# A change to a kernel

A Trainium2 kernel in raw Bass. Each change is traced through the code before it is run; then its result is given, and at the end why.

## The inputs

From the reference program:

~~~python
kernel_name = 'mk_perceiver_d1_seqx_r4_239a18'
~~~

The reference program's inputs, by name, type and shape:

~~~text
x: float32 [16, 64, 1024]
ctx_4096: float32 [16, 1024, 1024]
L0_xattn_x1_scale: float32 [1]
L0_xattn_x1_zp: float32 [1]
L0_xattn_x2_scale: float32 [1]
L0_xattn_x2_zp: float32 [1]
L0_attn_qkv_w: float32 [1024, 3072]
L0_attn_qkv_b: float32 [3072]
L0_attn_out_w: float32 [1024, 1024]
L0_attn_out_b: float32 [1024]
L0_ffn_W: float32 [1024, 1024]
L0_ffn_bias: float32 [1024]
L0_ffn_A: float32 [16, 16, 1024]
L0_ffn_Bf: float32 [16, 1024, 16]
L0_ffn_coeffs: float32 [16]
L0_ffn_scales: float32 [16]
~~~

## The kernel

This version passes the check below. Parts that the changes do not touch are left out, as marked.

~~~python
from contextlib import ExitStack
import numpy as np
import concourse.bass as bass
from concourse import mybir
P = 128
BATCH, SEQ, DM = 16, 64, 1024
CTX = 1024
HEADS, DH = 32, 32
HALF = DH // 2
PAIRS = BATCH // 2
KC = DM // P
NT = 512
RANK = 256
CHUNKS = 2 * CTX // P
GROUPS = 4
HPG = HEADS // GROUPS
EPS = 1e-5
MASK_SEL, MASK_VAL = 51.0, -1304.0
QMAX = 255.0
QMID = 128.0
XSC, WSC, CSC = 64.0, 64.0, 16.0
CODE_BASE = 1024.0
CODE_PAIR = 9.473556003354462e+21
RAW, RING = 2, 6
# ... lines 25 to 30 stand in the diff
ACT = mybir.ActivationFunctionType
AX = mybir.AxisListType
C_ID, C_COS, C_SIN, C_SCAL, C_END = 0, 128, 160, 192, 196
H_ID, H_SEL, H_MASK, H_END = 0, 128, 256, 320
def build(nc, x, ctx_in, consts, consts16, scal, qkv_w, out_w, bias_rows, out_bias, ffn_wt, ffn_bias, lora_a, lora_b, lora_w, out):
    x_pair = x.rearrange("(i b) t d -> i (b t) d", b=2)
    out_pair = out.rearrange("(i b) t d -> i (b t) d", b=2)
    ctx_v = ctx_in.rearrange("(i b) (c p) n -> i b c p n", b=2, p=P)
    x2_dram = nc.dram_tensor("x2_scratch", (PAIRS, P, DM), F32, kind="Internal").ap()
    es = ExitStack()
    with es:
        def sb(name, shape, dt):
            return es.enter_context(nc.sbuf_tensor(name, shape, dt))
        def sem(name):
            return es.enter_context(nc.semaphore(name))
        wq = sb("wq", [P, 2, KC, 3 * DM], F16)
        wo = sb("wo", [P, 2, KC, DM], F16)
        wq_h, wq_l = wq[:, 0, :, :], wq[:, 1, :, :]
        wo_h, wo_l = wo[:, 0, :, :], wo[:, 1, :, :]
        xa = sb("xa", [P, DM], F32)
        xb = sb("xb", [P, DM], F32)
        lnt = sb("lnt", [P, DM], F32)
        q1t = sb("q1t", [P, KC, 2, 2, SEQ], F16)
        xn_h = sb("xn_h", [P, KC, P], F16)
        xn_l = sb("xn_l", [P, KC, P], F16)
        raw = sb("raw", [P, RAW, DM], F32)
        code = sb("code", [P, RING, DM], F16)
        rope = sb("rope", [P, 4, NT], F32)
        at = sb("at", [P, 5 * DM], F32)
        cst = sb("cst", [P, C_END], F32)
        c16 = sb("c16", [P, H_END], F16)
        bias_t = sb("bias_t", [P, 2, NT], F16)
# ... lines 63 to 70 left out
        qc = sb("qc", [P, 6], F32)
# ... lines 72 to 87 left out
        uses = [len(range(n, CHUNKS, 3)) for n in range(3)]
# ... lines 89 to 92 left out
        cosb = cst[:, C_COS:C_COS + DH].unsqueeze(1).to_broadcast([P, NT // DH, DH])
        sin_lo = cst[:, C_SIN:C_SIN + HALF].unsqueeze(1).to_broadcast([P, NT // DH, HALF])
        sin_hi = cst[:, C_SIN + HALF:C_SIN + DH].unsqueeze(1).to_broadcast([P, NT // DH, HALF])
        ident16 = c16[:, H_ID:H_ID + P]
        row_of = c16[:, H_SEL:H_SEL + P]
        mask_rows = c16[:, H_MASK:H_MASK + SEQ].unsqueeze(1).to_broadcast([P, HPG, SEQ])
# ... lines 99 to 108 left out
        wt_early = raw[:, :, :].rearrange("p r (h n) -> p (r h) n", n=NT)
# ... lines 110 to 119 left out
        D = [es.enter_context(nc.psum_tensor(f"dense{n}", [P, NT], F32)) for n in range(2)]
        T = [es.enter_context(nc.psum_tensor(f"turn{n}", [P, NT], F32)) for n in range(2)]
        S = [es.enter_context(nc.psum_tensor(f"score{n}", [P, NT], F32)) for n in range(2)]
        XX = es.enter_context(nc.psum_tensor("cross", [P, 2 * NT], F32))
        X = [XX[:, n * NT:(n + 1) * NT] for n in range(2)]
        s_scal = sem("s_scal")
        s_cst = sem("s_cst")
        s_c16 = sem("s_c16")
        s_ones = sem("s_ones")
        s_orow = sem("s_orow")
        s_ospread = sem("s_ospread")
        s_outb = sem("s_outb")
        s_brow = sem("s_brow")
        s_bset = sem("s_bset")
        s_bhi = sem("s_bhi")
        s_blo = sem("s_blo")
        s_x0 = sem("s_x0")
        s_x = sem("s_x")
        s_x1 = sem("s_x1")
        s_xs = sem("s_xs")
        s_slot = [sem(f"s_slot{n}") for n in range(3)]
        s_ctx0 = [sem(f"s_ctx0_{n}") for n in range(CHUNKS)]
        s_w = [sem(f"s_w{n}") for n in range(W_ALL)]
        s_fill = sem("s_fill")
        s_whi = sem("s_whi")
        s_wlo = sem("s_wlo")
        s_dv = sem("s_dv")
        s_qc = sem("s_qc")
        s_a = sem("s_a")
        s_xn = sem("s_xn")
        s_xnhalf = sem("s_xnhalf")
        s_at = sem("s_at")
        s_ah = sem("s_ah")
        s_xt = sem("s_xt")
        s_xh = sem("s_xh")
        s_xl = sem("s_xl")
# ... lines 156 to 161 stand in the diff
        s_rt = sem("s_rt")
        s_qr = sem("s_qr")
        s_qkt = sem("s_qkt")
        s_qke = sem("s_qke")
        s_v = sem("s_v")
        s_sc = sem("s_sc")
        s_sub = sem("s_sub")
        s_exp = sem("s_exp")
        s_p = sem("s_p")
        s_pt = sem("s_pt")
        s_pte = sem("s_pte")
        s_pv = sem("s_pv")
        s_ch = sem("s_ch")
        s_cl = sem("s_cl")
        s_out = sem("s_out")
        s_o = sem("s_o")
        s_st = sem("s_st")
        s_lora = [sem(f"s_lora{n}") for n in range(4)]
        s_lw = sem("s_lw")
        s_lws = sem("s_lws")
        s_lhi = sem("s_lhi")
        s_llo = sem("s_llo")
        s_wt = [sem(f"s_wt{n}") for n in range(5)]
        s_fb = sem("s_fb")
        s_wf = sem("s_wf")
        s_wsum = sem("s_wsum")
        s_wfh = sem("s_wfh")
        s_wfl = sem("s_wfl")
        s_x2 = [sem(f"s_x2{n}") for n in range(2)]
        s_n3 = sem("s_n3")
# ... lines 192 to 201 left out
        def x_rows(i):
            return xa if isinstance(i, int) and i == 0 else xb
        def above(value):
            return not isinstance(value, int) or value > 0
        qkt_slot = [0, 2, 1, 3]
        def order(i):
            return (0, 1, 2, 3, 4, 5) if isinstance(i, int) and i == 0 else (0, 2, 1, 3, 4, 5)
        def merge_unit(u):
            return u % KC, slice(u // KC * NT, (u // KC + 1) * NT)
        def wt_unit(u):
            k, cols = merge_unit(u)
            if u < 4:
                return wt_early[:, u, :]
            return wt_lnt[:, u - 4, :] if u < 6 else wt[:, k, cols]
# ... lines 216 to 226 left out
        def chunk0_stage(c):
            return o_stage[c] if c < KC else k_stage[c - KC]
# ... lines 229 to 231 left out
            return slots[c if c < 3 else (c - 7) % 3].rearrange("p (a n) -> p a n", a=2)
        def weight_parts(j):
            kc, col = j % KC, j // KC
            both = wq[:, :, kc, col * DM:(col + 1) * DM] if col < 3 else wo[:, :, kc, :]
            return [both[:, n, :].rearrange("p (a n) -> p a n", a=2) for n in range(2)]
        @block.scalar
        def _(act):
            act.dma_start(cst[:, C_SCAL:C_END], scal).then_inc(s_scal, 16)
            act.dma_start(c16[:, :], consts16).then_inc(s_c16, 16)
            act.dma_start(cst[:, 0:C_SCAL], consts).then_inc(s_cst, 16)
            def bias_high():
                act.wait_ge(s_brow, 48)
                act.activation(bias_t[:, :, :].rearrange("p a n -> p (a n)"), bias_stage, ACT.Copy, scale=WSC).then_inc(s_bhi, 1)
            def bias_spread():
                act.wait_ge(s_ospread, 2)
                for n in range(2):
                    act.activation(outb[:, n * NT:(n + 1) * NT], S[n][:, :], ACT.Copy).then_inc(s_outb, 1)
            def weight_hi(j):
                act.wait_ge(s_w[j], 16)
                if 2 * KC <= j < W_QKV:
                    act.wait_ge(s_wlo, j - 2 * KC + 1)
                elif j > W_QKV:
                    act.wait_ge(s_out, 2)
                    act.wait_ge(s_wlo, j)
                act.activation(weight_parts(j)[0], staged(j), ACT.Copy, scale=WSC).then_inc(s_whi, 1)
            def quantise(i, c):
                if isinstance(i, int) and i == 0:
                    src = chunk0_stage(c)
                    act.wait_ge(s_ctx0[c], 16)
                else:
                    n = c % 3
                    src = slots[n].rearrange("p (a n) -> p a n", a=2)
                    if isinstance(i, int) and i == 1:
                        src = chunk1_stage(c)
                        act.wait_ge(s_ctx0[c], 32)
                    else:
                        act.wait_ge(s_slot[n], 16 * (uses[n] * (i - 2) + c // 3 + 1))
                taken = CHUNKS * i + c - (CHUNKS % RING - 1 if c < CHUNKS % RING else RING - 1)
                if above(taken):
                    act.wait_ge(s_cmm, taken)
                low_bytes = code[:, c % RING, :].bitcast(U8T).rearrange("p (a n b) -> p a n b", a=2, b=2)[:, :, :, 0]
                if isinstance(i, int) and i == 0 and c == CHUNKS - 1:
                    low_bytes, src = low_bytes[:, 0, :], src[:, 0, :]
                act.activation(low_bytes, src, ACT.Identity, scale=qc[:, 1:2], bias=z2).then_inc(s_u8, 1)
            def x_high(i, e):
                act.wait_ge(s_xt, 2 * i + e + 1)
                act.activation(xn_h[:, 4 * e:4 * e + 4, :].rearrange("p k t -> p (k t)"), T[e][:, :],
                               ACT.Copy).then_inc(s_xh, 1)
            def a_high(i, e):
                act.wait_ge(s_at, 2 * i + e + 1)
                act.activation(q1t[:, 4 * e:4 * e + 4, :, 0, :],
                               T[e][:, :].rearrange("p (k b t) -> p k b t", k=4, b=2), ACT.Copy).then_inc(s_ah, 1)
            def qk_evac(i, j):
                act.wait_ge(s_qkt, 4 * i + j + 1)
                if j == 0 and not (isinstance(i, int) and i in (0, PAIRS - 1)):
                    act.wait_ge(s_xs, i + 2)
                act.activation(qkt[:, qkt_slot[order(i)[j]], :], T[j % 2][:, :], ACT.Copy).then_inc(s_qke, 1)
            def v_evac(i, n):
                act.wait_ge(s_qkv, 6 * i + 5 + n)
                act.activation(vv[:, n * NT:(n + 1) * NT], D[n][:, :], ACT.Copy, scale=1.0 / (XSC * WSC)).then_inc(s_v, 1)
            def exponent(i, g):
                act.wait_ge(s_sub, 4 * i + g + 1)
                act.activation(pr[:, g % 2, :], pr[:, g % 2, :], ACT.Exp).then_inc(s_exp, 1)
            def p_evac(i, g):
                act.wait_ge(s_pt, 4 * i + g + 1)
                if above(2 * i + g // 2):
                    act.wait_ge(s_pv, 2 * i + g // 2)
                act.activation(pt[:, g % 2, :], T[g % 2][:, :], ACT.Copy).then_inc(s_pte, 1)
            def c_high(i, half):
                act.wait_ge(s_pv, 2 * i + half + 1)
                ms, cols = slice(4 * half, 4 * half + 4), slice(half * NT // 2, (half + 1) * NT // 2)
                for b in range(2):
                    act.activation(c_h[:, ms, b * SEQ:(b + 1) * SEQ], S[b][:, cols].rearrange("p (m t) -> p m t", t=SEQ),
                                   ACT.Copy, scale=CSC).then_inc(s_ch, 1)
            def c_whole(half):
                act.wait_ge(s_pv, half + 1)
                ms, cols = slice(4 * half, 4 * half + 4), slice(half * NT // 2, (half + 1) * NT // 2)
                for b in range(2):
                    act.activation(c_full[:, ms, b * SEQ:(b + 1) * SEQ], S[b][:, cols].rearrange("p (m t) -> p m t", t=SEQ),
                                   ACT.Copy, scale=CSC * WSC).then_inc(s_cl, 1)
            def lora_high(n):
                act.wait_ge(s_lora[n], 16)
                if n == 0:
                    act.wait_ge(s_cmm, CHUNKS * PAIRS)
# ... lines 316 to 319 left out
            def merged_high(u):
                k, cols = merge_unit(u)
# ... lines 322 to 324 left out
                act.activation(wf_h[:, k, cols], wt_unit(u), ACT.Copy, scale=WSC).then_inc(s_wfh, 1)
# ... lines 326 to 444 left out
            bias_high()
            for c in range(4, 7):
                quantise(0, c)
            bias_spread()
            for c in range(7, CHUNKS):
                quantise(0, c)
            a_high(1, 0)
            a_high(1, 1)
            for j in range(6):
                weight_hi(j)
            x_high(0, 0)
            x_high(0, 1)
            first_pair()
            next_pair(1, True, True)
            with act.Fori(2, PAIRS - 2) as i:
                next_pair(i, True)
            next_pair(PAIRS - 2, False)
            last_pair(PAIRS - 1)
            def y_high(t, s):
                for e in range(2):
                    act.wait_ge(s_yt, 2 * t + e + 1)
                    act.activation(yn_h[s][:, 4 * e:4 * e + 4, :].rearrange("p k t -> p (k t)"), T[e][:, :],
                                   ACT.Copy).then_inc(s_yh, 1)
            y_high(0, 0)
            for u in range(8, 2 * KC):
                merged_high(u)
            y_high(1, 1)
            with act.Fori(1, PAIRS // 2) as j:
                for s in range(2):
                    y_high(2 * j + s, s)
# ... lines 475 to 480 stand in the diff
                n = c % 3
                if isinstance(i, int) and i == 1:
                    if c == 2:
                        sp.wait_ge(s_xt, 2)
                    elif 3 <= c < 7:
                        sp.wait_ge(s_wlo, c + 10)
                    elif 7 <= c < 10:
                        sp.wait_ge(s_u8, CHUNKS + c - 6)
                    elif c >= 10:
                        sp.wait_ge(s_u8, CHUNKS + c - 2)
                    sp.dma_start(chunk1_stage(c), ctx_v[i, c // KC, c % KC, :, :].rearrange("p (a n) -> p a n", a=2)).then_inc(s_ctx0[c], 16)
                    return
                if c == 2:
                    sp.wait_ge(s_xt, 2 * i)
                elif c >= 3:
                    sp.wait_ge(s_u8, CHUNKS * i + c - 2)
                else:
                    sp.wait_ge(s_u8, CHUNKS * i - (0 if c == 0 else 2))
                sp.dma_start(slots[n], ctx_v[i, c // KC, c % KC, :, :]).then_inc(s_slot[n], 16)
            def load_weight(j):
                if KC <= j < 2 * KC:
                    sp.wait_ge(s_u8, j - KC + 1)
                elif j == 2 * KC:
                    sp.wait_ge(s_at, 4)
                elif 2 * KC + 4 <= j < W_QKV:
                    sp.wait_ge(s_wlo, j - 11)
                elif W_QKV <= j < W_QKV + 3:
                    sp.wait_ge(s_wlo, j - 2)
                elif W_QKV + 3 <= j < W_ALL - 1:
                    sp.wait_ge(s_u8, j - 7)
# ... lines 511 to 515 left out
            def store_x2(i):
                sp.wait_ge(s_o, 2 * (i + 1))
                sp.dma_start(x2_dram[i, :, :], xa[:, :]).then_inc(s_st, 16)
# ... lines 519 to 522 left out
            for c in range(4, CHUNKS):
# ... lines 524 to 532 left out
            for c in range(12, CHUNKS):
# ... lines 534 to 538 left out
            def next_set(i, more):
# ... lines 540 to 542 left out
                for c in range(5, CHUNKS):
# ... lines 544 to 550 left out
            sp.wait_ge(s_u8, CHUNKS * PAIRS)
            wt_v = ffn_wt.rearrange("(k p) n -> p k n", p=P)
            def load_wt(n):
                ks = (slice(0, 4), slice(4, 6), slice(6, 8), slice(0, 4), slice(4, 8))[n]
                cols = slice(0, NT) if n < 3 else slice(NT, DM)
                sp.dma_start((wt_early, wt_lnt)[n] if n < 2 else wt[:, ks, cols], wt_v[:, ks, cols]).then_inc(s_wt[n], 16)
# ... lines 557 to 559 left out
            sp.wait_ge(s_cmm, CHUNKS * PAIRS)
# ... lines 561 to 578 left out
            def store(t, s):
                for n in range(2):
                    sp.wait_ge(s_res, 2 * t + n + 1)
                    cols = slice(n * NT, (n + 1) * NT)
                    sp.dma_start(out_pair[t, :, cols], yo[s][:, cols]).then_inc(s_end[s], 16)
# ... lines 584 to 593 left out
        def _(pool):
# ... lines 595 to 613 left out
        def _(dve):
            links = {"base": 0, "n": 0}
            def link(ins):
                links["n"] += 1
                ins.then_inc(s_dv, 1)
                dve.wait_ge(s_dv, links["base"] + links["n"])
            def mean_rstd(src, scale, mv=mv, nw=nw):
                dve.bn_stats(st[:, 0, :], src[:, 0:NT])
                link(dve.bn_stats(st[:, 1, :], src[:, NT:DM]))
                dve.memset(nw[:, 3:4], 0.0)
                link(dve.bn_aggr(mv[:, :], st[:, :, :].rearrange("p a b -> p (a b)")))
                h, y, t = nw[:, 1:2], nw[:, 0:1], nw[:, 2:3]
                link(dve.tensor_scalar(h, mv[:, 1:2], EPS, 0.5 / (scale * scale), ALU.add, ALU.mult))
                link(dve.tensor_scalar(t.bitcast(I32), h.bitcast(I32), 1, None, ALU.logical_shift_right))
                link(dve.tensor_scalar(y.bitcast(I32), t.bitcast(I32), -1.0, float(NEG_RSQRT_MAGIC), ALU.mult, ALU.add))
                for n in range(3):
                    link(dve.tensor_scalar(t, h, y, y, ALU.mult, ALU.mult))
                    link(dve.scalar_tensor_tensor(y, t, 1.5, y, ALU.subtract, ALU.mult))
            def row_stats(i, src):
                if isinstance(i, int) and i == 0:
                    dve.wait_ge(s_x0, 16)
                elif isinstance(i, int) and i == 1:
                    dve.wait_ge(s_x1, 16)
                else:
                    dve.wait_ge(s_x, 16 * (i - 1))
                mean_rstd(src, 1.0)
                a, b = ab[:, 0:1], ab[:, 1:2]
                link(dve.tensor_scalar(a, nw[:, 0:1], qc[:, 0:1], None, ALU.mult))
                link(dve.scalar_tensor_tensor(b, mv[:, 0:1], a, z1, ALU.mult, ALU.subtract))
            def row_codes(i, src):
                link(dve.tensor_scalar(q8_tile, src, ab[:, 0:1], ab[:, 1:2], ALU.mult, ALU.subtract))
                if above(i):
                    dve.wait_ge(s_at, 2 * i)
                dve.tensor_scalar(d16, q8_tile, QMID, None, ALU.subtract, ALU.add, accum_out=rs1[:, :]).then_inc(s_a, 1)
                dve.wait_ge(s_a, i + 1)
                link(dve.tensor_scalar(rs1[:, :], rs1[:, :], qc[:, 3:4], qc[:, 4:5], ALU.mult, ALU.add))
            def out_base(i):
                if isinstance(i, int) and i == 0:
                    dve.wait_ge(s_outb, 2)
                    dve.wait_ge(s_xn, 1)
                else:
                    dve.wait_ge(s_st, 16 * i)
                dve.tensor_tensor(xa[:, :], x_rows(i)[:, :], outb[:, :], ALU.add).then_inc(s_cp, 1)
            def x_shift(i):
                if isinstance(i, int) and i == 0:
                    src = lnt[:, :]
                elif isinstance(i, int) and i == 1:
                    src = xb[:, :]
                else:
                    dve.wait_ge(s_cp, i)
                    src = x_early
                dve.tensor_scalar(x_rows(i)[:, :], src, rs1[:, :], None, ALU.add).then_inc(s_xs, 1)
# ... lines 666 to 672 stand in the diff
            def norm2(i):
                dve.wait_ge(s_ce, 2 * i + 2)
                mean_rstd(x_rows(i)[:, :], XSC)
                if isinstance(i, int) and i == 0:
                    dve.tensor_scalar(lnt[:, 0:NT], x_rows(i)[:, 0:NT], mv[:, 0:1], nw[:, 0:1], ALU.subtract, ALU.mult).then_inc(s_xnhalf, 1)
                    dve.tensor_scalar(lnt[:, NT:DM], x_rows(i)[:, NT:DM], mv[:, 0:1], nw[:, 0:1], ALU.subtract, ALU.mult).then_inc(s_xn, 1)
                else:
                    dve.tensor_scalar(lnt[:, :], x_rows(i)[:, :], mv[:, 0:1], nw[:, 0:1], ALU.subtract, ALU.mult).then_inc(s_xn, 1)
            def x_low(i, e):
                dve.wait_ge(s_xh, 2 * i + e + 1)
                dve.tensor_tensor(xn_l[:, 4 * e:4 * e + 4, :].rearrange("p k t -> p (k t)"), T[e][:, :],
                                  xn_h[:, 4 * e:4 * e + 4, :].rearrange("p k t -> p (k t)"), ALU.subtract).then_inc(s_xl, 1)
            def weight_lo(j):
                dve.wait_ge(s_whi, j + 1)
                hi, lo = weight_parts(j)
                dve.scalar_tensor_tensor(lo, staged(j), WSC, hi, ALU.mult, ALU.subtract).then_inc(s_wlo, 1)
            def cross_evac(i, b):
                dve.wait_ge(s_cmm, CHUNKS * i + 8 * (b + 1))
# ... lines 691 to 696 stand in the diff
                    dve.wait_ge(s_qr, 4 * i + j)
                src = D[j % 2][:, :].rearrange("p (h d) -> p h d", d=DH)
                t1 = rope[:, 0, :].rearrange("p (h d) -> p h d", d=DH)
                t2 = rope[:, 1, :].rearrange("p (h d) -> p h d", d=DH)
                dve.tensor_tensor(t1, src, cosb, ALU.mult)
                dve.tensor_tensor(t2[:, :, 0:HALF], src[:, :, HALF:DH], sin_lo, ALU.mult)
                dve.tensor_tensor(t2[:, :, HALF:DH], src[:, :, 0:HALF], sin_hi, ALU.mult).then_inc(s_rt, 1)
                dve.wait_ge(s_rt, 4 * i + j + 1)
                if above(4 * i + j - 1):
                    dve.wait_ge(s_qkt, 4 * i + j - 1)
                dve.tensor_tensor(rope[:, 2 + j % 2, :], rope[:, 0, :], rope[:, 1, :], ALU.add).then_inc(s_qr, 1)
            def softmax_in(i, g):
                p3 = pr[:, g % 2, :].rearrange("p (h k) -> p h k", k=SEQ)
                s3 = S[g % 2][:, :].rearrange("p (h k) -> p h k", k=SEQ)
                dve.wait_ge(s_sc, 4 * i + g + 1)
                link(dve.tensor_reduce(smx[:, g % 2, :], s3, AX.X, ALU.max))
                if above(4 * i + g - 1):
                    dve.wait_ge(s_pt, 4 * i + g - 1)
                dve.tensor_tensor(p3, s3, smx[:, g % 2, :].unsqueeze(2).to_broadcast([P, HPG, SEQ]),
                                  ALU.subtract).then_inc(s_sub, 1)
            def softmax_out(i, g):
                p3 = pr[:, g % 2, :].rearrange("p (h k) -> p h k", k=SEQ)
                dve.wait_ge(s_exp, 4 * i + g + 1)
                link(dve.tensor_reduce(ssum[:, g % 2, :], p3, AX.X, ALU.add))
                link(dve.reciprocal(ssum[:, g % 2, :], ssum[:, g % 2, :]))
                dve.tensor_tensor(p3, p3, ssum[:, g % 2, :].unsqueeze(2).to_broadcast([P, HPG, SEQ]),
                                  ALU.mult).then_inc(s_p, 1)
            def c_low(i, half):
                ms, cols = slice(4 * half, 4 * half + 4), slice(half * NT // 2, (half + 1) * NT // 2)
                for b in range(2):
                    dve.wait_ge(s_ch, 4 * i + 2 * half + b - 3)
                    tokens = slice(b * SEQ, (b + 1) * SEQ)
                    dve.scalar_tensor_tensor(c_l[:, ms, tokens], S[b][:, cols].rearrange("p (m t) -> p m t", t=SEQ), CSC,
                                             c_h[:, ms, tokens], ALU.mult, ALU.subtract).then_inc(s_cl, 1)
            def out_evac(i, n):
                dve.wait_ge(s_out, 2 * i + n + 1)
                dve.wait_ge(s_cp, i + 1)
                dst = xa[:, n * NT:(n + 1) * NT]
                dve.scalar_tensor_tensor(dst, D[n][:, :], 1.0 / (CSC * WSC), dst, ALU.mult, ALU.add).then_inc(s_o, 1)
            def merged_sum(u):
# ... lines 737 to 739 left out
                dve.scalar_tensor_tensor(wt_unit(u), X[u % 2][:, :], 1.0 / (WSC * WSC), wt_unit(u), ALU.mult, ALU.add).then_inc(s_wsum, 1)
            def merged_low(u):
                k, cols = merge_unit(u)
                dve.wait_ge(s_wfh, u + 1)
                dve.scalar_tensor_tensor(wf_l[:, k, cols], wt_unit(u), WSC, wf_h[:, k, cols],
                                         ALU.mult, ALU.subtract).then_inc(s_wfl, 1)
# ... lines 746 to 750 left out
            def lora_weights():
                dve.wait_ge(s_lw, 16)
                dve.scalar_tensor_tensor(lw[:, :, 0:1], lw[:, :, 0:1], WSC, lw[:, :, 1:2], ALU.mult, ALU.mult).then_inc(s_lws, 1)
                dve.wait_ge(s_lws, 1)
            def lora_low(n):
                dve.wait_ge(s_lhi, n + 1)
                hi, lo = lora_parts(n)
                dve.scalar_tensor_tensor(lo, lora_stage[n], WSC if n < 2 else lw[:, n - 2, 0:1], hi, ALU.mult, ALU.subtract).then_inc(s_llo, 1)
            def first_pair():
# ... lines 760 to 776 left out
                cross_evac(1, 0)
# ... lines 778 to 781 left out
                cross_evac(1, 1)
# ... lines 783 to 788 left out
            def next_pair(i, more, late=False):
# ... lines 790 to 809 left out
                cross_evac(i + 1, 0)
# ... lines 811 to 818 left out
                cross_evac(i + 1, 1)
# ... lines 820 to 847 left out
                merged_sum(5)
                c_low(i, 0)
                for u in range(4):
                    merged_low(u)
                c_low(i, 1)
            link(dve.memset(pick[:, :, :], 0.0))
            for j in range(3):
                dve.memset(pick[32 * j:32 * j + 2, j, :], XSC)
            def bias_low():
                dve.wait_ge(s_bhi, 1)
                dve.scalar_tensor_tensor(bias_low_stage, bias_stage, WSC,
                                         bias_t[:, :, :].rearrange("p a n -> p (a n)"), ALU.mult, ALU.subtract).then_inc(s_bset, 1)
            dve.memset(q1t[:, :, :, 1, :], 1.0).then_inc(s_ones, 1)
            dve.wait_ge(s_scal, 16)
            link(dve.reciprocal(qc[:, 0:1], s1))
            link(dve.reciprocal(qc[:, 1:2], s2))
            link(dve.tensor_tensor(qc[:, 2:3], s1, s2, ALU.mult))
            link(dve.tensor_scalar(qc[:, 3:4], z2, -1.0, -CODE_BASE, ALU.mult, ALU.add))
            link(dve.tensor_tensor(qc[:, 3:4], qc[:, 3:4], qc[:, 2:3], ALU.mult))
            link(dve.tensor_scalar(qc[:, 5:6], z1, -1.0, QMID, ALU.mult, ALU.add))
            link(dve.tensor_scalar(qc[:, 4:5], qc[:, 3:4], qc[:, 5:6], float(CTX), ALU.mult, ALU.mult))
            dve.tensor_tensor(qc[SEQ:P, 2:3], qc[SEQ:P, 2:3], qc[SEQ:P, 5:6], ALU.mult).then_inc(s_qc, 1)
            dve.wait_ge(s_qc, 1)
            q8_tile = rope[:, 0, :].bitcast(U8T)[:, 0:DM]
            row_stats(0, lnt[:, :])
            row_codes(0, lnt[:, :])
            x_shift(0)
            row_stats(1, xb[:, :])
            row_codes(1, xb[:, :])
            bias_low()
# ... lines 878 to 884 stand in the diff
            x_low(0, 1)
            per_pair = 2 * STATS_LINKS + 4 + 2 + 3 * GROUPS
            def run(i):
                links["base"], links["n"] = start + per_pair * (i - 2), 0
                next_pair(i, True)
                assert links["n"] == per_pair, links["n"]
            first_pair()
            next_pair(1, True, True)
            start = links["n"]
            with dve.Fori(2, PAIRS - 2) as i:
                run(i)
            links["base"], links["n"] = start + per_pair * (PAIRS - 4), 0
            next_pair(PAIRS - 2, False)
            last_pair(PAIRS - 1)
            def stats3(s, k):
                dve.wait_ge(s_x2[s], 16 * (k + 1))
                mean_rstd(xs[s], XSC, mv3[s], nw3[s])
            def apply3(t, s):
                if isinstance(t, int) and t == 0:
                    dve.wait_ge(s_xt, 2 * PAIRS)
                    dve.wait_ge(s_wfl, 6)
                else:
                    dve.wait_ge(s_yt, 2 * t)
                dve.tensor_scalar(lnt[:, :], xs[s], mv3[s][:, 0:1], nw3[s][:, 0:1], ALU.subtract, ALU.mult).then_inc(s_n3, 1)
            def residual(t, s, k):
                dve.wait_ge(s_fb, 16)
                dve.wait_ge(s_cp, PAIRS)
                if above(32 * k):
                    dve.wait_ge(s_end[s], 32 * k)
                dve.tensor_tensor(yo[s], xs[s], fbias, ALU.add).then_inc(s_y0, 1)
# ... lines 915 to 920 left out
            def y_evac(t, s, n):
# ... lines 922 to 924 left out
                cols = slice(n * NT, (n + 1) * NT)
                dve.scalar_tensor_tensor(yo[s][:, cols], D[n][:, :], 1.0 / (XSC * WSC), yo[s][:, cols],
                                         ALU.mult, ALU.add).then_inc(s_res, 1)
# ... lines 928 to 978 left out
        def _(pe):
            def turn(bank, src, e, done):
                for k in range(4):
                    c = (4 * e + k) * P
                    ins = pe.transpose(bank[:, k * P:(k + 1) * P], src[:, c:c + P], ident)
                ins.then_inc(done, 1)
            def dense(bank, a_h, a_l, w_h, w_l, col, started, done, between={}, due=None, last=None):
                for k in range(KC):
                    if due:
                        due(k)
                    w_hi, w_lo = w_h[:, k, col:col + NT], w_l[:, k, col:col + NT]
                    pe.matmul(bank[:, :], a_h[:, k, :], w_hi, start=(k == 0 and not started), stop=False)
                    pe.matmul(bank[:, :], a_h[:, k, :], w_lo, start=False, stop=False)
                    ins = pe.matmul(bank[:, :], a_l[:, k, :], w_hi, start=False, stop=(k == KC - 1 and not last))
                    if k == KC - 1:
                        if last:
                            last()
                        else:
                            ins.then_inc(done, 1)
                    for step in between.get(k, ()):
                        step()
            def bias(n, begins):
                rows = slice(32 * (n % 3), 32 * (n % 3) + 32)
                return pe.matmul(D[begins][:, :], pick[rows, n % 3, 0:1].to_broadcast([32, P]), bias_t[rows, n // 3, :],
                                 start=bool(begins), stop=not begins)
            def first_bias(b, n):
                pe.matmul(D[b][:, :], pick[:, n % 3, 0:1].to_broadcast([P, P]), bias_t[:, n // 3, :], start=True, stop=False)
            def two_biases(i, j):
                bias(order(i)[j], 0).then_inc(s_qkv, 1)
                bias(order(i)[j + 1], 1)
            def chunk(i, c):
                b, kc = c // KC, c % KC
                if c == 0:
                    pe.wait_ge(s_ah, 2 * (i + 1))
                    if above(4 * i):
                        pe.wait_ge(s_ce, 2 * i)
# ... lines 1015 to 1024 stand in the diff
            def a_turn(i, e):
                for k in range(4):
                    c = (4 * e + k) * P
                    ins = pe.matmul(T[e][:, k * P:(k + 1) * P], d16[:, c:c + P], ident16, start=True, stop=True)
                ins.then_inc(s_at, 1)
            def qk_turn(i, j):
                pe.wait_ge(s_qr, 4 * i + j + 1)
                turn(T[j % 2], rope[:, 2 + j % 2, :], 0, s_qkt)
            def tiles_due(start):
                return lambda n: pe.wait_ge(s_wlo, start + n + 1)
            def qkv(i, j, between={}, due=None):
                n = order(i)[j]
                if j == 0 and above(2 * i - 1):
                    pe.wait_ge(s_o, 2 * i - 1)
                elif j in (2, 4):
                    pe.wait_ge(s_rt, 4 * i + j - 1)
                def both_biases():
                    if j == 0:
                        if above(2 * i):
                            pe.wait_ge(s_o, 2 * i)
                    else:
                        pe.wait_ge(s_rt, 4 * i + j)
                    two_biases(i, j)
                dense(D[j % 2], xn_h, xn_l, wq_h, wq_l, n * NT, j % 2 == 1, s_qkv, between, due, both_biases if j % 2 == 0 else None)
            def next_codes(i):
                pe.wait_ge(s_a, i + 1)
                for e in range(2):
                    a_turn(i, e)
            def scores(i, half):
                done = 3 + half if isinstance(i, int) and i == 0 else 2 * half + 2
# ... lines 1055 to 1061 left out
                for n in range(2):
                    rows = slice(n * SEQ, (n + 1) * SEQ)
                    pe.matmul(S[n][:, :], row_of[rows, :], mask_rows[rows, :, :], start=True, stop=False)
                for m in range(4):
                    for b in range(2):
                        c, col = m * P + b * SEQ, (2 * m + b) * SEQ
                        for g in range(GROUPS):
                            n, par = g // 2, g % 2
                            rows = slice(32 * g, 32 * g + 32)
                            ins = pe.matmul(S[n][par * SEQ:(par + 1) * SEQ, col:col + SEQ], qkt[rows, 2 * half, c:c + SEQ],
                                            qkt[rows, 2 * half + 1, c:c + SEQ], start=False, stop=(m == 3 and b == 1))
                            if m == 3 and b == 1 and par:
                                ins.then_inc(s_sc, 1)
# ... lines 1075 to 1084 left out
            def values(i, half):
                for m in range(4 * half, 4 * half + 4):
                    for b in range(2):
                        rows = slice(b * SEQ, (b + 1) * SEQ)
                        for g in range(GROUPS):
                            h, c = 4 * m + g, m % 4 * P + g % 2 * SEQ
                            ins = pe.matmul(S[b][32 * g:32 * g + 32, m * SEQ:(m + 1) * SEQ], vv[rows, h * DH:(h + 1) * DH],
                                            pt[rows, g // 2, c:c + SEQ], start=True, stop=True)
                ins.then_inc(s_pv, 1)
            def project(i, n, half, between={}):
                if half == 0:
                    pe.wait_ge(s_v, 2 * i + n + 1)
                if n == 0:
                    pe.wait_ge(s_cl, 4 * i + 2 * half + 2)
                    if isinstance(i, int) and i == 1:
                        pe.wait_ge(s_wlo, W_QKV + 4 * half + 4)
                cols = slice(n * NT, (n + 1) * NT)
                for k in range(4 * half, 4 * half + 4):
                    pe.matmul(D[n][:, :], c_h[:, k, :], wo_h[:, k, cols], start=(k == 0), stop=False)
                    pe.matmul(D[n][:, :], c_h[:, k, :], wo_l[:, k, cols], start=False, stop=False)
                    ins = pe.matmul(D[n][:, :], c_l[:, k, :], wo_h[:, k, cols], start=False, stop=(k == KC - 1))
                    if k == KC - 1:
                        ins.then_inc(s_out, 1)
                    for step in between.get(k, ()):
                        step()
            def project_whole(n, half, between={}):
# ... lines 1111 to 1114 left out
                for k in range(4 * half, 4 * half + 4):
                    if n == 0:
                        pe.wait_ge(s_w[W_QKV + k], 16)
                    ins = pe.matmul(D[n][:, :], c_full[:, k, :], staged(W_QKV + k)[:, n, :], start=(k == 0), stop=(k == KC - 1))
                    if k == KC - 1:
                        ins.then_inc(s_out, 1)
# ... lines 1121 to 1135 left out
            def merge(u):
                k, cols = merge_unit(u)
                if u == 0:
                    pe.wait_ge(s_llo, 4)
                    pe.wait_ge(s_ce, 2 * PAIRS)
                if u >= 2:
                    pe.wait_ge(s_wsum, u - 1)
                rank_rows = slice(k * P, (k + 1) * P)
                for j in range(2):
                    pe.matmul(X[u % 2][:, :], la[j][0][:, rank_rows], lb[j][0][:, cols], start=(j == 0), stop=False)
                    pe.matmul(X[u % 2][:, :], la[j][0][:, rank_rows], lb[j][1][:, cols], start=False, stop=False)
                    ins = pe.matmul(X[u % 2][:, :], la[j][1][:, rank_rows], lb[j][0][:, cols], start=False, stop=(j == 1))
                ins.then_inc(s_wf, 1)
            def y_turn(t):
                pe.wait_ge(s_n3, t + 1)
                for e in range(2):
                    if isinstance(t, int) and t == 0:
# ... lines 1153 to 1166 left out
            def high(j, ks, rows, due=None, between={}):
                n = order(0)[j]
                for k in ks:
                    if due:
                        due(k)
                    for a in rows:
                        pe.matmul(D[j % 2][:, :], a[:, k, :], wq_h[:, k, n * NT:(n + 1) * NT], start=False, stop=False)
                    for step in between.get(k, ()):
                        step()
            def low(j, due=None, between={}):
                n = order(0)[j]
                for k in range(KC):
                    if due:
                        due(k)
                    ins = pe.matmul(D[j % 2][:, :], xn_h[:, k, :], wq_l[:, k, n * NT:(n + 1) * NT], start=False, stop=(k == KC - 1))
                    if k == KC - 1:
                        ins.then_inc(s_qkv, 1)
# ... lines 1184 to 1187 left out
            def bias_to_rows():
                pe.wait_ge(s_cst, 16)
                pe.wait_ge(s_orow, 16)
                for n in range(2):
                    pe.matmul(S[n][:, :], ident[0:1, 0:1].to_broadcast([1, P]), outb[0:1, n * NT:(n + 1) * NT],
# ... lines 1193 to 1236 left out
                def codes_turned(e):
                    if ahead:
                        pe.wait_ge(s_ah, 2 * i + 3 + e)
                pe.wait_ge(s_xl, 2 * i + 2)
                qkv(i, 0, {5: [at(next_codes, i + 1)]} if ahead else {})
                qkv(i, 1, {0: [at(c, 0)], 2: [at(c, 1)], 4: [at(codes_turned, 0), at(qk_turn, i, 0)], 5: [at(c, 2), at(m, 0)], 7: [at(c, 3)]})
                qkv(i, 2, {1: [at(c, 4)], 3: [at(codes_turned, 1), at(qk_turn, i, 1)], 4: [at(c, 5), at(m, 1)], 6: [at(scores, i, 0)], 7: [at(c, 6)]})
                qkv(i, 3, {1: [at(c, 7)], 2: [at(m, 2)], 5: [at(turned, i, 0), at(qk_turn, i, 2)], 6: [at(turned, i, 2), at(p_turn, i, 0)], 7: [at(p_turn, i, 1)]})
                qkv(i, 4, {1: [at(m, 3)], 4: [at(evacuated, i, 1), at(qk_turn, i, 3)], 6: [at(c, 8)], 7: [at(c, 9)]})
                qkv(i, 5, {0: [at(scores, i, 1)], 1: [at(c, 10, 11), at(m, 4)], 2: [at(c, 12, 13), at(m, 5)], 3: [at(c, 14, 15), at(values_due, i, 0)], 4: [at(values, i, 0)],
                           6: [at(evacuated, i, 0), at(p_turn, i, 2)], 7: [at(p_turn, i, 3)]})
                project(i, 0, 0, {2: [at(values_due, i, 1)], 3: [at(values, i, 1)]})
                project(i, 1, 0)
                if ahead:
                    x_turn(i + 1)
                else:
                    merge(6)
                    merge(7)
                project(i, 0, 1)
                project(i, 1, 1)
            pe.wait_ge(s_c16, 16)
            next_codes(0)
            pe.wait_ge(s_ones, 1)
            for n in range(4):
                chunk(0, n)
            bias_to_rows()
            for n in range(4, CHUNKS):
                chunk(0, n)
            pe.wait_ge(s_ah, 2)
            next_codes(1)
# ... lines 1267 to 1272 stand in the diff
            with pe.Fori(2, PAIRS - 1) as i:
                next_pair(i, True)
            next_pair(PAIRS - 1, False)
            y_turn(0)
            for u in range(8, 12):
                merge(u)
            def merged_due(n):
                return lambda k: pe.wait_ge(s_wfl, KC * n + k + 1)
            def ffn(t, s, n, first=False):
                if n == 0:
                    pe.wait_ge(s_yl, 2 * t + 2)
                if first:
                    pe.wait_ge(s_o, 2 * PAIRS - 1 + n)
                else:
                    pe.wait_ge(s_res, 2 * t - 1 + n)
                between = {k: [at(merge, 12 + k)] for k in range(4)} if first and n == 0 else {}
                if first and n == 1:
                    between = {3: [at(y_turn, 1)]}
                dense(D[n], yn_h[s], yn_l[s], wf_h, wf_l, n * NT, False, s_ffn, between, merged_due(n) if first else None)
            def two(j, first, last):
                for s in range(2):
                    t = 2 * j + s
                    ffn(t, s, 0, first and s == 0)
                    if (s == 0 or not last) and not (first and s == 0):
                        y_turn(t + 1)
                    ffn(t, s, 1, first and s == 0)
            two(0, True, False)
            with pe.Fori(1, PAIRS // 2 - 1) as j:
                two(j, False, False)
            two(PAIRS // 2 - 1, False, True)
def _constants():
    t = np.arange(P) % SEQ
# ... lines 1305 to 1309 left out
def _constants16():
    t = np.arange(P)
    hidden = np.arange(SEQ)[None, :] > (t % SEQ)[:, None]
    mask = np.where(hidden, MASK_VAL, 0.0)
    row_of = np.where(t[:, None] % SEQ == t[None, :] % SEQ, MASK_SEL, 0.0)
    return np.concatenate([np.eye(P), row_of, mask], axis=1).astype(np.float16)
def kernel(**inputs):
# ... lines 1317 to 1321 left out
    rows = a["L0_attn_qkv_b"].reshape(2, 3, NT).transpose(1, 0, 2).reshape(3, 1, 2 * NT)
    arrays = {
# ... lines 1324 to 1330 left out
        "bias_rows": f(np.broadcast_to(rows, (3, 2, 2 * NT)).reshape(6, 2 * NT)),
# ... lines 1332 to 1341 left out
    result = nc.dram_tensor("result", (BATCH, SEQ, DM), F32, kind="ExternalOutput").ap()
# ... lines 1343 to 1345 left out
~~~

## The check

Each version is built for the chip and then run in the instruction-level simulator with its race detector on. The run must end, and the outputs must be finite and agree with the reference within bounds. A version can fail by a data race, a semaphore race, a deadlock, NaN or inf, wrong values, a read of memory that it has not written, or a refusal by the build. The simulator fills memory that was never written with NaN and refuses most reads of bytes that still belong to an earlier tile.

## Change 1, to the kernel above

~~~diff
--- before.py
+++ after.py
@@ -25,6 +25,7 @@
 NEG_RSQRT_MAGIC = 0x5F3759DF - (1 << 22) - (1 << 31)
 W_QKV, W_ALL = 24, 32
 STATS_LINKS = 11
+WARM = 36
 F32, F16 = mybir.dt.float32, mybir.dt.float16
 I32, U8T = mybir.dt.int32, mybir.dt.uint8
 ALU = mybir.AluOpType
@@ -156,6 +157,8 @@
         s_u8 = sem("s_u8")
         s_u8half = sem("s_u8half")
         s_cmm = sem("s_cmm")
+        s_clast = sem("s_clast")
+        s_cbank = sem("s_cbank")
         s_ce = sem("s_ce")
         s_cp = sem("s_cp")
         s_qkv = sem("s_qkv")
@@ -475,6 +478,10 @@
         @block.sync
         def _(sp):
             def load_chunk(i, c):
+                if isinstance(i, int) and i == 0 and c == CHUNKS - 1:
+                    for n in range(2):
+                        sp.dma_start(chunk0_stage(c)[:, n, :], ctx_v[0, c // KC, c % KC, :, n * NT:(n + 1) * NT]).then_inc(s_clast if n else s_ctx0[c], 16)
+                    return
                 if isinstance(i, int) and i == 0:
                     sp.dma_start(chunk0_stage(c), ctx_v[0, c // KC, c % KC, :, :].rearrange("p (a n) -> p a n", a=2)).then_inc(s_ctx0[c], 16)
                     return
@@ -666,7 +673,7 @@
                 dve.wait_ge(s_xs, i + 1)
             def last_codes():
                 c = CHUNKS - 1
-                dve.wait_ge(s_ctx0[c], 16)
+                dve.wait_ge(s_clast, 16)
                 dve.wait_ge(s_cmm, c - RING + 1)
                 low_bytes = code[:, c % RING, :].bitcast(U8T).rearrange("p (a n b) -> p a n b", a=2, b=2)[:, 1, :, 0]
                 dve.tensor_scalar(low_bytes, chunk0_stage(c)[:, 1, :], qc[:, 1:2], z2, ALU.mult, ALU.add).then_inc(s_u8half, 1)
@@ -691,6 +698,19 @@
                 rows = slice(b * SEQ, (b + 1) * SEQ)
                 link(dve.scalar_tensor_tensor(x_rows(i)[rows, :], XX[0:SEQ, :], qc[0:SEQ, 2:3], x_rows(i)[rows, :], ALU.mult, ALU.add))
                 dve.scalar_tensor_tensor(x_rows(i)[rows, :], XX[SEQ:P, :], qc[SEQ:P, 2:3], x_rows(i)[rows, :], ALU.mult, ALU.add).then_inc(s_ce, 1)
+            def cross_evac_last():
+                rows = slice(SEQ, P)
+                for n in range(2):
+                    cols = slice(n * NT, (n + 1) * NT)
+                    dve.wait_ge(s_cmm, CHUNKS - 1 + n)
+                    if n == 0:
+                        dve.wait_ge(s_cbank, 1)
+                    link(dve.scalar_tensor_tensor(xa[rows, cols], XX[0:SEQ, cols], qc[0:SEQ, 2:3], xa[rows, cols], ALU.mult, ALU.add))
+                    ins = dve.scalar_tensor_tensor(xa[rows, cols], XX[SEQ:P, cols], qc[SEQ:P, 2:3], xa[rows, cols], ALU.mult, ALU.add)
+                    if n == 0:
+                        link(ins)
+                    else:
+                        ins.then_inc(s_ce, 1)
             def rotate(i, j):
                 dve.wait_ge(s_qkv, 6 * i + j + 1)
                 if above(4 * i + j):
@@ -878,7 +898,7 @@
             x_shift(1)
             cross_evac(0, 0)
             last_codes()
-            cross_evac(0, 1)
+            cross_evac_last()
             norm2(0)
             weight_lo(0)
             x_low(0, 0)
@@ -1015,10 +1035,11 @@
                 if c == KC:
                     pe.wait_ge(s_ce, 2 * i + 1)
                 pe.wait_ge(s_u8, CHUNKS * i + c + 1)
-                if isinstance(i, int) and i == 0 and c == CHUNKS - 1:
-                    pe.wait_ge(s_u8half, 1)
                 lhs = q1t[:, kc, b, :, :].rearrange("p h t -> p (h t)")
                 for n in range(2):
+                    if n and isinstance(i, int) and i == 0 and c == CHUNKS - 1:
+                        ins.then_inc(s_cbank, 1)
+                        pe.wait_ge(s_u8half, 1)
                     ins = pe.matmul(X[n][:, :], lhs, code[:, c % RING, n * NT:(n + 1) * NT],
                                     start=(kc == 0), stop=(kc == KC - 1))
                 ins.then_inc(s_cmm, 1)
@@ -1267,6 +1288,8 @@
             pe.wait_ge(s_blo, 48)
             started(0)
             started(1)
+            for _ in range(WARM):
+                pe.matmul(S[0][:, 0:SEQ + P], row_of, c16[:, H_SEL:H_END], start=True, stop=True)
             x_turn(0, first=True)
             first_pair()
             next_pair(1, True)
~~~

### Trace

1. Hunks in order.
- `WARM = 36` is a new constant.
- New semaphores are `s_clast` and `s_cbank`.
- `load_chunk(0, 15)` becomes two half-width DMAs, one incrementing `s_ctx0[15]`, the other `s_clast`.
- `last_codes` waits on `s_clast` instead of `s_ctx0[15]`.
- New `cross_evac_last` reads `XX` per 512-column bank and updates `xa[64:128]`. It waits on `s_cmm` and `s_cbank` and increments `s_dv` and `s_ce`.
- Its call replaces `cross_evac(0, 1)`.
- PE `chunk(0, 15)` moves the `s_u8half` wait between the two matmuls and adds `s_cbank` to the first.
- PE adds 36 matmuls into `S[0][:, 0:192]` before `x_turn(0, first=True)`.

2. Split load. The stage view is [128, 2, 512]. `chunk0_stage(c)[:, n, :]` is [128, 512], and the source columns `n * NT:(n + 1) * NT` are [128, 512] of the same chunk. Index `a` of `"p (a n)"` names the same columns, so the layout is unchanged. ACT for i = 0, c = 15 trims `src[:, 0, :]` and waits `s_ctx0[c], 16`, which is exactly the half 0 DMA. DVE reads `[:, 1, :]` after `s_clast, 16`, the half 1 DMA. Each semaphore has one DMA in flight at that point, so a full 16 cannot be made of two transfers.

3. Does the second use of `s_ctx0[15]` still add up? Pair 1 does `.then_inc(s_ctx0[c], 16)` once and ACT waits 32. The total is 16 (half 0) + 16 = 32. Could a pair 1 increment mix with the pair 0 wait of 16? The SP load for c >= 10 waits `s_u8, CHUNKS + c - 2` = 29, long after ACT consumed pair 0. The counts hold. The SP call sites are in left-out lines; the printed `load_chunk` is the only visible issuer of this chunk.

4. Code bytes. Chunk 15 uses ring slot 15 % 6 = 3. ACT writes half 0 after `s_cmm` 10 (15 - 5), and DVE writes half 1 after `s_cmm` 10 (15 - 6 + 1). Chunk 9, the previous user of slot 3, is then done. PE waits `s_u8` 16, then its n = 0 matmul reads `code[:, 3, 0:512]` only. Can it meet DVE's write? DVE writes the low bytes of elements 512 to 1023, which are disjoint. The n = 1 matmul reads those after `pe.wait_ge(s_u8half, 1)`. The next user of slot 3 is pair 1, c = 3, with taken = 19 - 3 = 16. That is `s_cmm` 16, attached to the n = 1 matmul, so both readers have ended.

5. Which instruction receives `s_cbank`? In the loop at n = 1, `ins` still holds the n = 0 matmul, so `ins.then_inc(s_cbank, 1)` attaches to the bank 0 matmul with kc = 7, stop=True. The rebound `ins` gets `s_cmm`. Each has one increment at completion, and `s_cbank` is raised only once in the kernel. At n = 0 the guard `if n and ...` is false, so no unbound name or stale instruction is used.

6. DVE `cross_evac_last`, n = 0: `s_cmm` >= 15, then `s_cbank` >= 1, so bank 0 has its final sum. It reads `XX[0:64, 0:512]` and `XX[64:128, 0:512]`, bank 0 only. PE may write `X[1]`, the next 2 KiB bank. The Trainium skill's PSUM page puts a collision at bank and quadrant, so different banks run together. n = 1: `s_cmm` >= 16, raised by the bank 1 matmul, with PE finished in both banks. Nothing else writes `XX` before `chunk(1, 0)`, which waits `s_ce, 2`.

7. The in-place update of `xa`. First instruction, n = 0: `link` raises `s_dv` and waits. The second reads the result and is itself linked. n = 1 has other columns: link, then the second instruction increments `s_ce`. The old rule was one link and one `s_ce`; now there are three links and one `s_ce`. `norm2(0)` waits `s_ce, 2`: one from `cross_evac(0, 0)` and one here, so neither can be missing. The earlier writer of `xa`, `x_shift(0)`, is followed by `dve.wait_ge(s_xs, i + 1)` in the context.

8. Two added links: does a constant base go wrong? `start = links["n"]` is taken after `next_pair(1, ...)`, so the shift is absorbed. `run` uses `start + per_pair * (i - 2)`, and the assertion concerns only `next_pair`. The tail uses `start` again. For i = 2, 3 and PAIRS - 3 = 5 the bases are start, start + per_pair and start + 3 * per_pair, then start + 4 * per_pair for pair 6, agreeing with `PAIRS - 4` = 4.

9. Operand legality in the evacuation. The only PSUM tensor input is `XX`; `xa` is the single SBUF tensor and `qc` a pointer scalar. Output and in1 start at partition 64. Thus there are not two SBUF tensor inputs in different quadrants. The partition shapes, 64 each, are those of the old form with fewer columns. `qc[SEQ:P, 2:3]` was set before `s_qc`.

10. Can a cycle arise? DVE order is `cross_evac(0, 0)` (needs `s_cmm` 8), `last_codes` (needs 10 and the DMA), then the evacuation. PE's n = 0 matmul needs only `s_u8` 16 from ACT; n = 1 needs `s_u8half`, issued by DVE before it waits for `s_cbank`. ACT for chunk 15 needs `s_cmm` 10. Each wait points backwards, so there is no loop.

11. Warm-up shapes. `row_of` is [128, 128] fp16. `c16[:, 128:320]` is [128, 192] fp16, and the output is `S[0][:, 0:192]` fp32, 768 bytes inside one bank. K = 128 on both. `pe.wait_ge(s_c16, 16)` precedes, so the constants have landed. Values are 51 and -1304, and the products are finite in fp32.

12. Is `S[0]` free at that point? `bias_to_rows` wrote it, and ACT's `bias_spread` reads it with no PE wait on `s_outb` visible. Could a warm-up matmul overtake that read? ACT issues `bias_spread()` before `quantise(0, 7)`, and PE passed `chunk(0, 15)` with `s_u8` >= 16. All increments of `s_u8` are ACT's. The skill describes ACT's queue as strict FIFO, and the sixteenth quantise ends after the two bias copies; it also stands many instructions behind them. The read is ordered before the warm-up.

13. Does the warm-up destroy anything live or leave bits behind? `started(0)` and `started(1)` concern the dense accumulation by name, their bodies being left out; `D` is another bank anyway. `S[0]` is next used by `scores(0, 0)`, which opens with `start=True` over all 512 columns of `S[n]`, on both row halves. The second opening clears the bank's bits, then the existing second matmul overwrites; nothing here adds to old bits beyond what was set before. In fact the two matmuls run over n = 0, 1, one per bank, so the word "second" above was wrong: each `S[n]` has one opener writing all 128 partitions. Warm-up data vanish under it. No ACT or DVE instruction reads `S[0]` in between in the printed lines, and PE writes land in order.

14. Semaphore total: two more on top of the declared list, where the large groups are 16 and 32. The visible list stays below the 256 on the core, of which some are reserved. SBUF and PSUM are unchanged.

15. Weighing: no fault followed. The riskiest new access is the DVE read of bank 0 while PE may be in bank 1. It is closed by `dve.wait_ge(s_cbank, 1)` together with the column slice. Next is the warm-up write of `S[0]` after the ACT read, closed by `s_u8` reaching 16. The residual risk is in left-out call sites and `started`. The forecast is a pass.

Verdict before the run: it passes the check (chance of passing: 88 in 100).

### Result

The version passed the check. It also gave the right result on a Trainium2 chip.

## Why change 1 passed

A near version failed with a semaphore race:

~~~text
SemaphoreRace: Activation (I-106) waits for semaphore $133 s_ctx0_15 >= 16, which can be met by SP (I-839) (incremented it to 16) and also by SP (I-840) (incremented it to 32): on hardware the wait may pass after either.
~~~

From that version to this one:

~~~diff
--- before.py
+++ after.py
@@ -26,5 +26,5 @@
 W_QKV, W_ALL = 24, 32
 STATS_LINKS = 11
-WARM = 40
+WARM = 36
 F32, F16 = mybir.dt.float32, mybir.dt.float16
 I32, U8T = mybir.dt.int32, mybir.dt.uint8
@@ -158,4 +158,5 @@
         s_u8half = sem("s_u8half")
         s_cmm = sem("s_cmm")
+        s_clast = sem("s_clast")
         s_cbank = sem("s_cbank")
         s_ce = sem("s_ce")
@@ -266,5 +267,5 @@
                     if isinstance(i, int) and i == 1:
                         src = chunk1_stage(c)
-                        act.wait_ge(s_ctx0[c], 48 if c == CHUNKS - 1 else 32)
+                        act.wait_ge(s_ctx0[c], 32)
                     else:
                         act.wait_ge(s_slot[n], 16 * (uses[n] * (i - 2) + c // 3 + 1))
@@ -480,5 +481,5 @@
                 if isinstance(i, int) and i == 0 and c == CHUNKS - 1:
                     for n in range(2):
-                        sp.dma_start(chunk0_stage(c)[:, n, :], ctx_v[0, c // KC, c % KC, :, n * NT:(n + 1) * NT]).then_inc(s_ctx0[c], 16)
+                        sp.dma_start(chunk0_stage(c)[:, n, :], ctx_v[0, c // KC, c % KC, :, n * NT:(n + 1) * NT]).then_inc(s_clast if n else s_ctx0[c], 16)
                     return
                 if isinstance(i, int) and i == 0:
@@ -673,5 +674,5 @@
             def last_codes():
                 c = CHUNKS - 1
-                dve.wait_ge(s_ctx0[c], 32)
+                dve.wait_ge(s_clast, 16)
                 dve.wait_ge(s_cmm, c - RING + 1)
                 low_bytes = code[:, c % RING, :].bitcast(U8T).rearrange("p (a n b) -> p a n b", a=2, b=2)[:, 1, :, 0]
~~~

The easiest place to break was the split load of chunk 15. `.then_inc(s_clast if n else s_ctx0[c], 16)` gives each half-width DMA its own semaphore. ACT's wait of 16 on `s_ctx0[15]` can therefore be met only by the half that it quantises, and DVE waits `s_clast, 16` for the other. Pair 1 adds 16 to `s_ctx0[15]` for ACT's wait of 32, only after its own `s_u8` wait of 29.

In the near version both halves used `.then_inc(s_ctx0[c], 16)`. ACT waited 16, DVE 32, and pair 1 waited 48. The message names SP I-839 and I-840 as able to meet Activation's wait. They raise the count to 16 and 32, so they are the two halves; pair 1's load would raise it to 48. The deciding rule comes from the message. The Trainium skill's DMA page gives the chip reason: with two DMAs in flight on one semaphore, early completions of the later one can fill the count before the first has fully landed.

The early PSUM read is guarded by `dve.wait_ge(s_cbank, 1)`, raised by the bank 0 matmul, while PE may write bank 1. The warm-up's write to `S[0]` follows ACT's bias copies, since PE has already needed `s_u8` 16.

The trace in hindsight. Step 2 decided it: one DMA in flight per semaphore; step 3 checked the later 32. Recounted: 29, 10, 16, three links, 768 bytes and the bases all hold. Step 13 first said "The second opening clears the bank's bits"; each `S[n]` has one opener, as the same step then corrected. Step 9 tested only the tensor inputs: in the first instruction of each half `qc[0:SEQ, 2:3]` starts at partition 0 while `xa[rows, cols]` starts at 64. The Vector page says the compiler back end refuses differing starts, scalar included, yet this version built and ran right on the chip, so page and result disagree. Steps 2 and 13 rest partly on left-out call sites and `started`; the result supports them.

To carry over. When one DMA is split into two that different engines await, check that each increment a wait does not count is ordered after that wait or after the increments it counts, and recount later waits on the reused semaphore.
